# A change to a kernel

A Trainium2 kernel in raw Bass. Each change is traced through the code before it is run; then its result is given, and at the end why.

## The inputs

From the reference program:

~~~python
kernel_name = 'mk_decoder_postln_d2_seqx_r8_653d2b'
~~~

The reference program's inputs, by name, type and shape:

~~~text
x: float32 [4, 256, 256]
ctx_512: float32 [4, 256, 64]
L0_attn_q_a_w: float32 [256, 192]
L0_attn_q_a_ln_w: float32 [192]
L0_attn_q_b_w: float32 [192, 6144]
L0_attn_kv_a_w: float32 [256, 128]
L0_attn_kv_a_ln_w: float32 [64]
L0_attn_kv_b_w: float32 [64, 8192]
L0_attn_o_w: float32 [4096, 256]
L0_xattn_Wq: float32 [64, 64]
L0_xattn_Wk: float32 [64, 64]
L0_xattn_gamma_raw: float32 []
L0_ffn_Wr: float32 [256, 7]
L0_ffn_br: float32 [7]
L0_ffn_gate_bias: float32 [7]
L0_ffn_Wup: float32 [7, 256, 256]
L0_ffn_bup: float32 [7, 256]
L0_ffn_Wgate: float32 [7, 256, 256]
L0_ffn_bgate: float32 [7, 256]
L0_ffn_Wdown: float32 [7, 256, 256]
L0_ffn_bdown: float32 [7, 256]
L0_ffn_Wsu: float32 [256, 256]
L0_ffn_bsu: float32 [256]
L0_ffn_Wsg: float32 [256, 256]
L0_ffn_bsg: float32 [256]
L0_ffn_Wsd: float32 [256, 256]
L0_ffn_bsd: float32 [256]
L1_attn_Wqkv: float32 [256, 768]
L1_attn_bqkv: float32 [768]
L1_attn_Wout: float32 [256, 256]
L1_attn_bout: float32 [256]
L1_xattn_W_k: float32 [64, 64]
L1_xattn_b_k: float32 [64]
L1_xattn_ln_gamma: float32 [256]
L1_xattn_ln_beta: float32 [256]
L1_ffn_w_gate: float32 [1024, 256]
L1_ffn_w_up: float32 [1024, 256]
L1_ffn_w_down: float32 [256, 1024]
~~~

## The kernel

This version passes the check below. Parts that the changes do not touch are left out, as marked.

~~~python
from contextlib import ExitStack
import numpy as np
import concourse.bass as bass
from concourse import mybir
F32 = mybir.dt.float32
F32R = mybir.dt.float32r
U32 = mybir.dt.uint32
I32 = mybir.dt.int32
ALU = mybir.AluOpType
ACT = mybir.ActivationFunctionType
AX = mybir.AxisListType.X
P = 128
B, S, D = 4, 256, 256
T = B * S
NT = T // P
TB = S // P
DC = D // P
HALF = 512
NHALF = T // HALF
TH = HALF // P
CTX = 64
NH, QLR, KVLR, DR, DN, DV = 32, 192, 64, 64, 128, 128
QREST = QLR - P
DQK = DN + DR
GH = 4
NG = NH // GH
NEG = -1.0e30
Q0 = KVLR + DR
TOPK = int(S * 0.3)
ROUNDS = (TOPK - 1) // 8 + 1
E_ROUTED = 7
NE = E_ROUTED + 1
H1, HD1 = 16, 16
HS1 = 32
HEADS_PER_TILE = P // HD1
G1 = H1 // GH
HID = 1024
HT = HID // P
MT = 2
NU = NHALF * HT // MT
LN_EPS = 1e-5
SCALE0 = float(DQK) ** -0.5
SCALE1 = float(HD1) ** -0.5
RSQRT_SEED, NEWTON_STEPS = float(0x5F3759DF), 3
U_EXPERT, U_QKV, U_FFN = NG, NG + NE, NG + NE + 1
N_UNITS = U_FFN + NU
class Pair:
    def __init__(self, hi, lo):
        self.hi, self.lo = hi, lo
    def __getitem__(self, key):
        return Pair(self.hi[key], self.lo[key])
def plain(ap):
    return ap.bitcast(F32)
class Signal:
    def __init__(self, sem, keys):
        self.sem = sem
        self.at = {key: n + 1 for n, key in enumerate(keys)}
    def __getitem__(self, key):
        return self.sem, self.at[key]
class Own:
    def __init__(self, sem):
        self.sem, self.n = sem, 0
    def __call__(self, ins):
        ins.then_inc(self.sem, 1)
        self.n += 1
        return self.sem, self.n
    @property
    def now(self):
        return self.sem, self.n
class Waits:
    def __init__(self, engine):
        self.engine, self.seen = engine, {}
    def wait_ge(self, sem, value):
        if self.seen.get(id(sem), 0) < value:
            self.engine.wait_ge(sem, value)
            self.seen[id(sem)] = value
class Turns:
    def __init__(self):
        self.place, self.before, self.latest = {}, {}, {}
    def take(self, turn, place):
        self.place[turn], self.before[turn] = place, self.latest.get(place)
        self.latest[place] = turn
class Ring:
    def __init__(self, turns, places):
        self.turns, self.places, self.n = turns, places, 0
    def take(self, turn):
        self.turns.take(turn, self.places[self.n % len(self.places)])
        self.n += 1
def attention_group(b, g):
    return [[("q", b, g)], [("qT", b, g)], [("s", b, g, 0)], [("s", b, g, 1), ("norm", b, g, 0)],
            [("norm", b, g, 1), ("pT", b, g, 0)], [("pT", b, g, 1)], [("pv", b, g)], [("out", b, g)]]
def group_weights(g):
    return [[("w_q", g)], [("w_v", g)]]
def learned_adjacency():
    steps = [[("adj_gate",), ("adj_qk", 0)], [("adj_qk", 1)]]
    for b in range(B):
        steps += [[("adj_sim", b)]] + [[("adj_top", b, k)] for k in range(ROUNDS)]
        steps += [[("adj_mask", b, i)] for i in range(TB)] + [[("adj_T", b)]]
    return steps
def after_attention(b):
    return [[("att_stats", b)], [("att_mix", b)], [("mix_norm", b)], [("xT", "experts", b)],
            [("route_gate", b)], [("route_soft", b)], [("route_T", b)], [("route_bias", b)]]
def expert(e, h):
    return [[("e_u", e, h)], [("e_gate", e, h)], [("e_split", e, h)], [("e_down", e, h)]]
def after_experts(h):
    return ([[("exp_stats", h)], [("exp_norm", h)]] + [[]] * (2 * h)
            + [[("xT", "attn1", 2 * h + i)] for i in range(2)])
def project_qkv(b):
    return [[("qkv", b)], [("qkvT", b)]]
def attention1_group(b, g):
    return [[("mask1", b, g)], [], [("s1", b, g, 0)], [("s1", b, g, 1), ("norm1", b, g, 0)],
            [("norm1", b, g, 1), ("pT1", b, g, 0)], [("pT1", b, g, 1)], [("pv1", b, g)], [("out1", b, g)]]
def bilinear(b):
    parts = [("xT", "bilinear", b)], [("bi_kv", b)], [("bi_sim", b)]
    middle = [sum(parts, [])] if b == B - 1 else list(parts)
    return ([[("bi_stats", b)], [("bi_norm", b)]] + middle
            + [[("sim_stats", b)], [("sim_norm", b)], [("sim_max", b)], [("sim_exp", b)], [("sim_mix", b)],
               [("ffn_norm", b)], [("xT", "ffn", b)]])
def ffn(h, m):
    return [[("f_up", h, m)], [("f_split", h, m)], [("f_down", h, m)]]
def after_ffn(h):
    return [[("out_stats", h)], [("out_norm", h)]]
def make_plan():
    plan = [("down", 0), ("down_scale", 0), ("down", 1), ("w_q", 0), ("w_v", 0), ("down_scale", 1), ("down_T",)]
    background, done = [learned_adjacency(), [[("ctx_tok",)], [("ctx_T",)]]], set(plan)
    follow = {("w_v", NG - 2): [[("router_in",)]]}
# ... lines 127 to 134 left out
    def run(steps):
        for step in steps:
            while not all(n in done for n in needs.get(step, ())):
                advance()
            plan.append(step)
            done.add(step)
            if step in follow:
                background.append(list(follow[step]))
    def advance():
        for task in list(background):
            if task:
                run(task.pop(0))
            else:
                background.remove(task)
# ... lines 149 to 171 left out
    running, wait = [], 0
# ... lines 173 to 188 left out
PLAN = make_plan()
def stages(*names):
    return [step for step in PLAN if step[0] in names]
def build(nc, a, out_dram):
    with ExitStack() as ctx:
        write_program(nc, ctx, a, out_dram)
def write_program(nc, ctx, a, out_dram):
    def room(side="left"):
        stack = ctx.enter_context(ExitStack())
        def sb(name, shape, dt=F32):
            return stack.enter_context(nc.sbuf_tensor(name, shape, dt, side=side))
        return stack, sb
    def several(sb, name, n, shape, dt=F32):
        return [sb(f"{name}{i}", shape, dt) for i in range(n)]
    def pair(sb, name, shape):
        return Pair(sb(name + "_hi", shape, F32R), sb(name + "_lo", shape, F32R))
    def pairs(sb, name, n, shape):
        return [pair(sb, f"{name}{i}", shape) for i in range(n)]
    bank = [ctx.enter_context(nc.psum_tensor(f"bank{i}", [P, 512], F32)) for i in range(8)]
    _, sb = room()
    ident = sb("identity", [P, P])
    iota = sb("iota", [P, NE])
    x = sb("x", [P, NT, D])
    y = sb("y", [P, NT, D])
    xT = sb("xT_plain", [P, DC, T])
    xT_pair = pair(sb, "xT", [P, DC, T])
    qaT = xT_pair
    ctxT = sb("ctxT", [CTX, T])
    adjacency = sb("adjacency", [P, NT, D])
    kv_tok = sb("kv_tok", [P, NT, CTX])
    kvT = sb("kvT", [CTX, T])
    probs = several(sb, "probs", 8, [P, 2 * S])
    probsT = several(sb, "probsT", 6, [P, 2 * S])
    soft = several(sb, "soft", 14, [P, 3, 2])
    RAW, SPLIT = GH * (QLR + 2 * KVLR + D) + 2 * GH * DR, 3 * DC * D
# ... lines 224 to 234 left out
    rt_stat = several(sb, "rt_stat", 3, [P, TB, NE])
    probs_e = sb("probs_e", [P, NT, NE])
    probs_eT = several(sb, "probs_eT", 2, [NE, S])
    stat = several(sb, "stat", 5, [P, 3, 2 * TH])
    bn = several(sb, "bn", 5, [P, TH, 8])
    b_qkv = sb("b_qkv", [P, 3 * D])
    w_out1 = sb("w_out1", [P, G1, D])
    b_out1 = sb("b_out1", [P, D])
    ln_rows = sb("ln_rows", [P, 2, S])
# ... lines 244 to 246 left out
    heads0, sb = room()
    key_tok = sb("key_tok", [P, NT, KVLR + DR])
    ctx_pair = pairs(sb, "ctx_pair", 2, [P, 2, S])
    front0, sb0 = room()
# ... lines 251 to 263 left out
    kv_ln = sb("kv_ln", [P, KVLR])
    low = sb("low", [P, NT, Q0 + QLR + QREST])
    sums = sb("sums", [P, NHALF, 2, TH])
    square = sb("square", [P, 2, QLR])
    rope_tmp = sb("rope_tmp", [P, 2, NT, DR])
    start.close()
    q_tok = several(sb0, "q_tok", 3, [P, GH, P])
# ... lines 271 to 277 left out
    _, sb = room()
    v_tok = several(sb, "v_tok", 2, [P, TB, H1, HS1])
    qT1 = several(sb, "qT1", 2, [P, H1 // HEADS_PER_TILE, S])
    kT1 = several(sb, "kT1", 2, [P, H1 // HEADS_PER_TILE, S])
# ... lines 282 to 293 left out
    for name, *k in PLAN:
# ... lines 295 to 297 left out
        elif name == "down_T":
            for h in range(NHALF):
                for c in range(2):
                    banks.take(("qaT", h, c), 2 * c + h)
                banks.take(("keyT", h), 6 + h)
        elif name == "w_q":
            trans.take(("absorb", *k))
        elif name == "w_v":
# ... lines 306 to 366 left out
    def signal(name, keys):
        names.append(name)
        return Signal(ctx.enter_context(nc.semaphore(name)), list(keys))
    def keys(name, *tails):
        every = [tuple(k) for n, *k in PLAN if n == name]
        for tail in tails:
            every = [k + (t,) for k in every for t in tail]
        return every
    def heads(name):
        return [(b, g, 2 * half + i) for n, b, g, half in stages(name) for i in range(2)]
    tiles_of = {h: range(h * TH, (h + 1) * TH) for h in range(NHALF)}
    low_ready = signal("low_ready", range(NT))
    lowT_ready = signal("lowT_ready", [k for h in range(NHALF) for k in ((h, 0), (h, 1), (h, "key"))])
    absorbed = signal("absorbed", keys("w_q"))
    vo_ready = signal("vo_ready", keys("w_v"))
    q_ready = signal("q_ready", keys("q", range(TB)))
    qT_ready = signal("qT_ready", keys("qT", range(TB)))
    scored = signal("scored", heads("s"))
# ... lines 385 to 406 left out
    f_down_ready = signal("f_down_ready", keys("f_down"))
    low_even = signal("low_even", range(0, NT, 2))
    q_scaled = signal("q_scaled", range(NT))
    lowT_hi = signal("lowT_hi", [k for h in range(NHALF) for k in ((h, 0), (h, 1), (h, "key"))])
    rot_hi = signal("rot_hi", keys("w_q"))
    abs_hi = signal("abs_hi", keys("w_q"))
    vo_hi = signal("vo_hi", keys("w_v"))
    q_lat = signal("q_lat", keys("q", range(TB)))
# ... lines 415 to 449 left out
        elif name in ("f_up", "f_down") and k[1] % MT == MT - 1:
            u = k[0] * (HT // MT) + k[1] // MT + 2
            if u < NU:
                splits[step] = [(U_FFN + u, i) for i in ((0, 1) if name == "f_up" else (2,))]
    split_order = []
    for step in PLAN:
        split_order += ["router"] if step[0] == "router_in" else splits.get(step, [])
    split_hi = signal("split_hi", split_order)
    split_lo = signal("split_lo", split_order)
    low_odd = signal("low_odd", range(1, NT, 2))
    squared = signal("squared", range(NT))
    low_rsqrt = signal("low_rsqrt", range(NHALF))
    key_lat = signal("key_lat", range(NT))
    qaT_lo = signal("qaT_lo", [(h, c) for h in range(NHALF) for c in range(2)])
    rot_rest = signal("rot_rest", keys("w_q"))
    abs_rest = signal("abs_rest", keys("w_q"))
    vo_lo = signal("vo_lo", keys("w_v"))
    rope_parts = signal("rope_parts", keys("q", range(TB)))
    top = signal("top", [k + (r,) for k in heads("s") for r in range(2)])
    inverse = signal("inverse", heads("norm"))
    ctx_lo = signal("ctx_lo", keys("pv"))
    y_added = signal("y_added", keys("out"))
    adj_masked = signal("adj_masked", keys("adj_mask"))
    adj_done = signal("adj_done", keys("adj_T"))
    kv_tok_done = signal("kv_tok_done", [0])
    xT_lo = signal("xT_lo", [k for k in keys("xT") if k[0] != "bilinear"])
    seeded = signal("seeded", [s for s in PLAN if s in in_stat.place and s[0] != "down" and s != ("out_stats", 1)])
    x_normed = signal("x_normed", [(n, b) for n, *k in stages("att_mix", "mix_norm", "exp_norm", "bi_norm", "sim_norm",
                                                              "ffn_norm", "out_norm")
                                   for b in ([2 * k[0], 2 * k[0] + 1] if n in ("exp_norm", "out_norm") else k)])
    route_added = signal("route_added", keys("route_gate"))
    route_shifted = signal("route_shifted", keys("route_soft"))
    route_probs = signal("route_probs", keys("route_soft"))
    route_T_copied = signal("route_T_copied", keys("route_T"))
    route_done = signal("route_done", keys("route_bias"))
    e_u_lo = signal("e_u_lo", keys("e_u", range(DC)))
    e_g_lo = signal("e_g_lo", keys("e_split", range(DC)))
    e_added = signal("e_added", keys("e_down", range(TH)))
    qk_biased = signal("qk_biased", keys("qkv", range(TB)))
    qk_sin = signal("qk_sin", keys("qkv", range(TB)))
    v_biased = signal("v_biased", keys("qkv"))
    top1 = signal("top1", [k + (r,) for k in heads("s1") for r in range(2)])
    inverse1 = signal("inverse1", heads("norm1"))
    normed1_dve = signal("normed1_dve", heads("norm1"))
    y1_added = signal("y1_added", range(B))
    bi_max = signal("bi_max", keys("sim_max"))
    f_mult = signal("f_mult", keys("f_up"))
    f_g_lo = signal("f_g_lo", keys("f_split"))
    y2_added = signal("y2_added", [(h, i) for h in range(NHALF) for i in range(2)])
    key_rot = signal("key_rot", range(NHALF))
    q_twice = signal("q_twice", range(NT))
    rot_lo = signal("rot_lo", keys("w_q"))
    q_rot = signal("q_rot", keys("q", range(TB)))
    normed = signal("normed", heads("norm"))
    newton = signal("newton", [k for k in seeded.at])
    zeroed = signal("zeroed", ["w_out1", "router", "v_tok"])
    gated = signal("gated", keys("e_gate", range(DC)))
    qk_roped = signal("qk_roped", keys("qkv", range(TB)))
    masked_q = signal("masked_q", keys("mask1"))
    normed1 = signal("normed1", heads("norm1"))
    ln_scaled = signal("ln_scaled", keys("sim_norm"))
    own_dve, own_pool = (ctx.enter_context(nc.semaphore(n)) for n in ("own_dve", "own_pool"))
    names += ["own_dve", "own_pool"]
    def dma_semaphore(name):
        names.append(name)
        return ctx.enter_context(nc.semaphore(name))
    loaded = {n: dma_semaphore(f"loaded_{n}") for n in
              ("xT", "low", "const", "identity", "x", "ctx", "xattn", "attn1", "router")}
    raw_loaded = [[dma_semaphore(f"raw{i}_{part}") for part in "ab"] for i in range(2)]
    stored = [dma_semaphore(f"stored{b}") for b in range(B)]
    N_LOADS = {"xT": 1, "low": 2, "const": 4, "identity": 1, "x": 1, "ctx": 1, "xattn": 6, "attn1": 7 + GH, "router": 10}
    def landed(name):
        return loaded[name], 16 * N_LOADS[name]
    UNIT_LOADS = [(5, 2)] * NG + [(3, 0)] * NE + [(1, 0)] + [(3, 0)] * NU
    def raw_landed(n, part=0):
        return raw_loaded[n % 2][part], 16 * sum(UNIT_LOADS[m][part] for m in range(n % 2, n + 1, 2))
    def group_raw(g):
        t = w_raw[g % 2]
        cuts = np.cumsum([0, GH * QLR, GH * KVLR, 2 * GH * DR, GH * KVLR, GH * D])
        nope, k_lat, rot, v_lat, o = (t[:, int(m):int(n)] for m, n in zip(cuts[:-1], cuts[1:]))
        return (nope.rearrange("p (h q) -> p h q", h=GH), k_lat.rearrange("p (h d) -> p h d", h=GH),
                rot.rearrange("p (c h d) -> p c h d", c=2, h=GH), v_lat.rearrange("p (h d) -> p h d", h=GH),
                o.rearrange("p (h n) -> p h n", h=GH))
    N_Q = 2 * GH * P
    def group_q(g):
        w = w_split[g % 2]
        return Pair(*(t[:, 0:N_Q].rearrange("p (c h d) -> p c h d", c=2, h=GH) for t in (w.hi, w.lo)))
    def group_out(g):
        w = w_split[g % 2]
        return Pair(*(t[:, N_Q:].rearrange("p (j n) -> p j n", n=D) for t in (w.hi, w.lo)))
    def expert_view(t):
        return t[:, 0:SPLIT].rearrange("p (i c n) -> p i c n", i=3, c=DC)
    def expert_w(e):
        w = w_split[(U_EXPERT + e) % 2]
        return Pair(expert_view(w.hi), expert_view(w.lo))
    def qkv_view(t):
        return t[:, 0:SPLIT].rearrange("p (c n) -> p c n", c=DC)
    def qkv_w():
        w = w_split[U_QKV % 2]
        return Pair(qkv_view(w.hi), qkv_view(w.lo))
    N_GU = 2 * DC * MT * P
    def ffn_view(t):
        return (t[:, 0:N_GU].rearrange("p (i c n) -> p i c n", i=2, c=DC),
                t[:, N_GU:N_GU + MT * D].rearrange("p (m n) -> p m n", n=D))
    def ffn_w(u):
        w = w_split[(U_FFN + u) % 2]
        return [Pair(hi, lo) for hi, lo in zip(ffn_view(w.hi), ffn_view(w.lo))]
    def split_part(unit, i):
        raw, w = w_raw[unit % 2], w_split[unit % 2]
        if unit < U_QKV:
            return expert_view(raw)[:, i, :, :], Pair(expert_view(w.hi)[:, i, :, :], expert_view(w.lo)[:, i, :, :])
        if unit == U_QKV:
            return qkv_view(raw), Pair(qkv_view(w.hi), qkv_view(w.lo))
        views = [ffn_view(t) for t in (raw, w.hi, w.lo)]
        src, hi, lo = (v[0][:, i, :, :] if i < 2 else v[1] for v in views)
        return src, Pair(hi, lo)
    def split_room(unit, i):
        if unit < U_EXPERT + 2:
            g = NG - 2 + unit - U_EXPERT
            return [q_ready[B - 1, g, TB - 1] if i < 2 else out_ready[B - 1, g]]
        if unit < U_QKV:
            e = unit - U_EXPERT - 2
# ... lines 572 to 578 left out
    def batch_tiles(b):
        return range(TB * b, TB * b + TB)
    def cols(b):
        return slice(b * S, (b + 1) * S)
    def bank_left(turn):
# ... lines 584 to 586 left out
        return {
            "qaT": lambda: qaT_lo[tuple(k)], "keyT": lambda: lowT_hi[k[0], "key"],
            "absorb": lambda: abs_rest[tuple(k)], "vo": lambda: vo_lo[tuple(k)],
            "q": lambda: qT_copied[tuple(k)], "s": lambda: top[(*k, 1)], "pT": lambda: pT_copied[tuple(k)],
# ... lines 591 to 607 left out
    def bank_of(turn):
        return bank[banks.place[turn]]
    def bank_free(turn):
        before = banks.before[turn]
        return [] if before is None else [bank_left(before)]
    def probs_free(turn):
        before = in_probs.before[turn]
        if before is None:
            return []
        name, *k = before
        return {
            "s": lambda: [pT_ready[tuple(k)]], "s1": lambda: [pT1_ready[tuple(k)]],
            "e_u": lambda: [e_u_lo[tuple(k)], gated[tuple(k)]], "e_gate": lambda: [e_g_lo[tuple(k)]],
            "qk": lambda: [qkvT_ready[tuple(k)]], "f_up": lambda: [f_g_lo[tuple(k)]],
        }[name]()
    def probsT_free(turn):
        before = in_probsT.before[turn]
        if before is None:
            return []
        name, *k = before
        return [pv_ready[tuple(k)] if name == "pT" else pv1_ready[tuple(k)] if name == "pT1" else qk_roped[k[0], TB - 1]]
    def soft_free(turn):
        before = in_soft.before[turn]
        if before is None:
            return []
        return [normed[before[1:]] if before[0] == "s" else normed1[before[1:]]]
    def xT_room(tag, b):
        if tag == "experts":
            return q_ready[b, NG - 1, TB - 1]
        if tag == "attn1":
            return e_u_ready[NE - 1, b // 2, DC - 1]
        return v_ready[b,]
# ... lines 640 to 642 left out
        def __init__(self, n, every):
            self.n, self.every = n, list(every)
            self.at = {k: i for i, k in enumerate(self.every)}
        def place(self, *k):
            return self.at[k] % self.n
        def free(self, signal, *k, tail=()):
            i = self.at[k] - self.n
            return [] if i < 0 else [signal[self.every[i] + tail]]
# ... lines 651 to 656 left out
    def tensor_program(t):
        w = Waits(t)
        def mm(out, lhsT, rhs, start=True, stop=True, shared=False):
            return t.matmul(out, lhsT, rhs, start=start, stop=stop, skip_group_check=shared)
        def mm3(out, lhsT, rhs, start=True, stop=True, shared=False):
            mm(out, lhsT.hi, rhs.hi, start, False, shared)
            mm(out, lhsT.hi, rhs.lo, False, False, shared)
            return mm(out, lhsT.lo, rhs.hi, False, stop, shared)
        def mm3_chunks(out, terms):
            for c, (lhsT, rhs) in enumerate(terms):
                last = mm3(out, lhsT, rhs, c == 0, c == len(terms) - 1)
            return last
        def transpose(out, in_):
            rows = in_.shape[0]
            return t.transpose(out, in_, ident[0:rows, 0:rows])
        def wait_bank(turn):
            for s in bank_free(turn):
                w.wait_ge(*s)
            return bank_of(turn)
        for name, *k in PLAN:
            if name == "down":
                h, = k
                for tile in tiles_of[h]:
                    w.wait_ge(*landed("xT"))
                    w.wait_ge(*landed("low"))
                    out = wait_bank(("low", tile))[:, 0:Q0 + QLR]
                    mm(out, xT[:, 0, tile * P:(tile + 1) * P], w_down0[:, 0, :], True, False)
                    mm(out, xT[:, 1, tile * P:(tile + 1) * P], w_down0[:, 1, :], False, True).then_inc(low_ready.sem, 1)
            elif name == "down_T":
                w.wait_ge(*landed("identity"))
                for h in range(NHALF):
                    for c in range(2):
                        out = wait_bank(("qaT", h, c))
                        for i, tile in enumerate(tiles_of[h]):
                            w.wait_ge(*q_scaled[tile])
                            w.wait_ge(*q_twice[tile])
                            ins = transpose(out[:, i * P:(i + 1) * P], low[:, tile, Q0 + c * P:Q0 + (c + 1) * P])
                        ins.then_inc(lowT_ready.sem, 1)
                    w.wait_ge(*key_rot[h])
                    out = wait_bank(("keyT", h))
                    for i, tile in enumerate(tiles_of[h]):
                        w.wait_ge(*key_lat[tile])
                        ins = transpose(out[:, i * P:(i + 1) * P], key_tok[:, tile, :])
                    ins.then_inc(lowT_ready.sem, 1)
            elif name == "w_q":
                g, = k
                nope, k_lat, _, _, _ = group_raw(g)
                w.wait_ge(*raw_landed(g, 0))
                out = wait_bank(("absorb", g))[:, :].rearrange("p (c h d) -> p c h d", c=2, h=GH)
                for i in range(GH):
                    mm(out[:, 0, i, :], nope[:, i, 0:P], k_lat[:, i, :])
                    for at in (0, QREST):
                        ins = mm(out[at:at + QREST, 1, i, :], nope[:, i, P:], k_lat[:, i, :], shared=True)
                ins.then_inc(absorbed.sem, 1)
            elif name == "w_v":
                g, = k
                _, _, _, v_lat, o = group_raw(g)
                w.wait_ge(*raw_landed(g, 1))
                out = wait_bank(("vo", g))
                for i in range(GH):
                    ins = mm(out[i % 2 * KVLR:(i % 2 + 1) * KVLR, i // 2 * D:(i // 2 + 1) * D],
                             v_lat[:, i, :], o[:, i, :], shared=True)
                ins.then_inc(vo_ready.sem, 1)
            elif name == "q":
                b, g = k
                w_q = group_q(g)
                w.wait_ge(*rot_lo[g,])
                w.wait_ge(*rot_rest[g,])
                w.wait_ge(*abs_rest[g,])
                w.wait_ge(*qaT_lo[NHALF - 1, 1])
                for i, tile in enumerate(batch_tiles(b)):
                    out = wait_bank(("q", b, g, i))[:, :]
                    at = slice(tile * P, (tile + 1) * P)
                    mm3(out, qaT[:, 0, at], w_q[:, 0, :, :], True, False)
                    mm(out, qaT.hi[:, 1, at], w_q.hi[:, 1, :, :], False, False)
                    mm(out, qaT.lo[0:QREST, 1, at], w_q.hi[0:QREST, 1, :, :], False, True).then_inc(q_ready.sem, 1)
            elif name == "qT":
                b, g = k
                for i in range(TB):
                    w.wait_ge(*q_lat[b, g, i])
                    w.wait_ge(*q_rot[b, g, i])
                    src = q_tok[q_tok_place(b, g, i)]
                    for h in range(GH):
                        ins = transpose(bank_of(("q", b, g, i))[:, h * P:(h + 1) * P], src[:, h, :])
                    ins.then_inc(qT_ready.sem, 1)
            elif name == "s":
                b, g, half = k
                w.wait_ge(*qT_copied[b, g, TB - 1])
                w.wait_ge(*lowT_hi[NHALF - 1, "key"])
                q, keys_b = qT[qT_place(b, g)], keyT[:, cols(b)]
                for h in (2 * half, 2 * half + 1):
                    out = wait_bank(("s", b, g, h))
                    mm(out[:, 0:S], q[:, h, P:S], keys_b)
                    mm(out[:, S:S + P], q[:, h, 0:P], keys_b[:, 0:P]).then_inc(scored.sem, 1)
            elif name == "pT":
                b, g, half = k
                for h in (2 * half, 2 * half + 1):
                    p = probs[in_probs.place["s", b, g, h]]
                    w.wait_ge(*normed[b, g, h])
                    out = wait_bank(("pT", b, g, h))
                    transpose(out[:, 0:P], p[:, S:S + P])
                    transpose(out[:, P:2 * P], p[:, 0:P])
                    transpose(out[:, 2 * P:3 * P], p[:, P:S]).then_inc(pT_ready.sem, 1)
            elif name == "pv":
                b, g = k
                t0, t1 = batch_tiles(b)
                w.wait_ge(*key_lat[NT - 1])
                bank_pv = wait_bank(("pv", b, g))
                for h in range(GH):
                    out = bank_pv[h % 2 * KVLR:(h % 2 + 1) * KVLR, h // 2 * S:(h // 2 + 1) * S]
                    p = probsT[in_probsT.place["pT", b, g, h]]
                    w.wait_ge(*pT_copied[b, g, h])
                    mm(out, key_tok[:, t0, 0:KVLR], p[:, 0:S], True, False, True)
                    mm(out[:, P:S], key_tok[:, t1, 0:KVLR], p[:, S:S + P], False, True, True).then_inc(pv_ready.sem, 1)
            elif name == "out":
                b, g = k
                c, w_out = ctx_pair[ctx_place(b, g)], group_out(g)
                w.wait_ge(*ctx_lo[b, g])
                w.wait_ge(*vo_lo[g,])
                out = wait_bank(("out", b, g))
                for i in range(TB):
                    ins = mm3_chunks(out[:, i * D:(i + 1) * D],
                                     [(c[:, j, i * P:(i + 1) * P], w_out[:, j, :]) for j in range(2)])
                ins.then_inc(out_ready.sem, 1)
            elif name == "adj_qk":
                i, = k
                w.wait_ge(*landed("xattn"))
                w.wait_ge(*landed("ctx"))
                for h in range(NHALF):
                    out = wait_bank(("adj_qk", i, h))[0:CTX, :]
                    mm(out, w_qk_x[:, i, :], ctxT[:, h * HALF:(h + 1) * HALF]).then_inc(adj_qk_ready.sem, 1)
            elif name == "adj_sim":
                b, = k
                w.wait_ge(*adj_qk_copied[1, NHALF - 1])
                for i, tile in enumerate(batch_tiles(b)):
                    out = wait_bank(("adj_sim", b, i))[:, 0:S]
                    mm(out, qk_x[:, 0, tile * P:(tile + 1) * P], qk_x[:, 1, cols(b)]).then_inc(sim_ready.sem, 1)
            elif name == "adj_T":
                b, = k
# ... lines 796 to 802 left out
            elif name == "ctx_tok":
                w.wait_ge(*landed("xattn"))
                w.wait_ge(*landed("ctx"))
                out = wait_bank(("ctx_tok",))[:, :].rearrange("p (t d) -> p t d", d=CTX)
                for tile in range(NT):
                    ins = mm(out[:, tile, :], ctxT[:, tile * P:(tile + 1) * P], w_kv_x[:, :])
                ins.then_inc(ctx_ready.sem, 1)
            elif name == "ctx_T":
                for h in range(NHALF):
                    out = wait_bank(("ctx_T", h))[0:CTX, :]
                    mm(out, w_kv_x[:, :], ctxT[:, h * HALF:(h + 1) * HALF]).then_inc(ctx_ready.sem, 1)
            elif name == "xT":
                tag, b = k
# ... lines 816 to 822 left out
            elif name == "route_gate":
                b, = k
                w.wait_ge(*split_lo["router"])
                w.wait_ge(*xT_lo["experts", b])
                out = wait_bank(("route_gate", b))[:, 0:TB * NE].rearrange("p (t e) -> p t e", e=NE)
# ... lines 828 to 838 left out
            elif name == "route_bias":
                b, = k
                w.wait_ge(*route_T_copied[b,])
                w.wait_ge(*landed("router"))
                out = wait_bank(("route_bias", b))
                for i in range(TB):
                    ins = mm(out[:, i * D:(i + 1) * D], probs_eT[b % 2][:, i * P:(i + 1) * P], b_down[:, :])
                ins.then_inc(route_ready.sem, 1)
            elif name == "e_u":
# ... lines 848 to 896 left out
            elif name == "s1":
# ... lines 898 to 901 left out
                for h in (2 * half, 2 * half + 1):
                    out = wait_bank(("s1", b, g, h))
                    for i in range(TB):
                        ins = mm(out[:, i * S:(i + 1) * S], qm[:, h, i * P:(i + 1) * P], keys_b)
                    ins.then_inc(scored1.sem, 1)
            elif name == "pT1":
# ... lines 908 to 917 left out
            elif name == "pv1":
# ... lines 919 to 921 left out
                for h in range(GH):
                    p = probsT[in_probsT.place["pT1", b, g, h]]
                    w.wait_ge(*pT1_copied[b, g, h])
                    for j in range(TB):
                        ins = mm(bank_pv[h * HS1:(h + 1) * HS1, 0:S], v_tok[b % 2][:, j, g * GH + h, :],
                                 p[:, j * S:(j + 1) * S], j == 0, j == TB - 1, True)
                    ins.then_inc(pv1_ready.sem, 1)
            elif name == "out1":
# ... lines 930 to 934 left out
                for i in range(TB):
                    ins = mm(bank_of(("out1", b, 0))[:, i * D:(i + 1) * D], ctx1[ctx1_place(b, g)][:, i * P:(i + 1) * P],
                             w_out1[:, g, :], g == 0 and i == 0, g == G1 - 1, True)
                ins.then_inc(out1_ready.sem, 1)
            elif name == "bi_kv":
# ... lines 940 to 943 left out
                for c in range(DC):
                    ins = mm(out, kv_tok[:, TB * b + c, :], xT[:, c, cols(b)], c == 0, c == DC - 1)
                ins.then_inc(bi_kv_ready.sem, 1)
            elif name == "bi_sim":
# ... lines 948 to 951 left out
                for i in range(TB):
                    ins = mm(out[:, i * S:(i + 1) * S], outT[b % 2][:, i * P:(i + 1) * P], kvT[:, cols(b)])
                ins.then_inc(bi_sim_ready.sem, 1)
            elif name == "f_up":
# ... lines 956 to 965 left out
            elif name == "f_down":
# ... lines 967 to 972 left out
                for i in range(TH):
                    if m == 0 and i % 2 == 0:
                        wait_bank(("f_down", h, i // 2))
                    ins = mm3(bank_of(("f_down", h, i // 2))[:, i % 2 * D:(i % 2 + 1) * D], gp[:, i * P:(i + 1) * P],
                              w_dn[:, m % MT, :], m == 0 and i % 2 == 0, m == HT - 1, True)
                ins.then_inc(f_down_ready.sem, 1)
    def scalar_program(s):
        w = Waits(s)
        def copy(out, in_, **kw):
            return s.activation(out, in_, ACT.Copy, **kw)
        for step in PLAN:
# ... lines 984 to 989 left out
            elif name == "down_scale":
# ... lines 991 to 993 left out
                for i, tile in enumerate(tiles_of[h]):
                    w.wait_ge(*q_twice[tile])
                    q = low[:, tile, Q0:Q0 + QLR]
                    copy(q, q, scale=r[:, i:i + 1]).then_inc(q_scaled.sem, 1)
            elif name == "down_T":
                w.wait_ge(*landed("const"))
                for h in range(NHALF):
                    at = slice(h * HALF, (h + 1) * HALF)
                    for c in range(2):
                        w.wait_ge(*lowT_ready[h, c])
                        copy(qaT.hi[:, c, at], bank_of(("qaT", h, c))[:, :], scale=q_ln[:, c:c + 1]).then_inc(lowT_hi.sem, 1)
                    w.wait_ge(*lowT_ready[h, "key"])
                    copy(keyT[:, at], bank_of(("keyT", h))[:, :]).then_inc(lowT_hi.sem, 1)
            elif name == "w_q":
                g, = k
                _, _, rot, _, _ = group_raw(g)
                w_q = group_q(g)
                w.wait_ge(*raw_landed(g, 0))
                if g >= 2:
                    w.wait_ge(*out_ready[B - 1, g - 2])
                copy(w_q.hi[:, :, :, KVLR:], rot).then_inc(rot_hi.sem, 1)
                w.wait_ge(*absorbed[g,])
                out = bank_of(("absorb", g))[:, :].rearrange("p (c h d) -> p c h d", c=2, h=GH)
                copy(w_q.hi[:, :, :, 0:KVLR], out).then_inc(abs_hi.sem, 1)
            elif name == "w_v":
                g, = k
                w.wait_ge(*vo_ready[g,])
                copy(group_out(g).hi, bank_of(("vo", g))[:, :].rearrange("p (j n) -> p j n", n=D)).then_inc(vo_hi.sem, 1)
            elif name == "q":
                b, g = k
                for i in range(TB):
                    dst = q_tok[q_tok_place(b, g, i)]
                    src = bank_of(("q", b, g, i))[:, :].rearrange("p (h d) -> p h d", d=P)
                    w.wait_ge(*q_ready[b, g, i])
                    w.wait_ge(*rope_parts[b, g, i])
                    for free in q_tok_turns.free(qT_ready, b, g, i):
# ... lines 1030 to 1096 left out
            elif name == "router_in":
                w.wait_ge(*landed("router"))
                copy(w_router.hi[:, :, :], w_router_in[:, :, :]).then_inc(split_hi.sem, 1)
            elif name == "route_soft":
# ... lines 1101 to 1197 left out
    def vector_program(v):
        w, own = Waits(v), Own(own_dve)
        def ts(out, in0, s1, s2, op0, op1=None):
            if op1 is None:
                return v.tensor_scalar(out, in0, s1, None, op0)
            return v.tensor_scalar(out, in0, s1, s2, op0, op1)
        def tt(out, in0, in1, op):
            return v.tensor_tensor(out, in0, in1, op)
        def stt(out, in0, s, in1, op0, op1):
            return v.scalar_tensor_tensor(out=out, in0=in0, scalar=s, in1=in1, op0=op0, op1=op1)
        def seed(ve, r, src, eps):
            own(ts(ve, src, eps, None, ALU.add))
            w.wait_ge(*own.now)
            own(ts(r.bitcast(I32), ve.bitcast(I32), 1, None, ALU.logical_shift_right))
            w.wait_ge(*own.now)
            return ts(r.bitcast(I32), r.bitcast(I32), -1.0, RSQRT_SEED, ALU.mult, ALU.add)
        def newton_steps(ve, r, s):
            for _ in range(NEWTON_STEPS):
                w.wait_ge(*own.now)
                own(stt(s, r, -0.5, r, ALU.mult, ALU.mult))
                w.wait_ge(*own.now)
                own(tt(s, s, ve, ALU.mult))
                w.wait_ge(*own.now)
                last = stt(r, s, 1.5, r, ALU.add, ALU.mult)
                if _ < NEWTON_STEPS - 1:
                    own(last)
            return last
# ... lines 1225 to 1241 left out
        def normalise(step, tiles):
            place = in_stat.place[step]
            if step in seeded.at:
                w.wait_ge(*newton[step])
            else:
                w.wait_ge(*own.now)
            for i, (dst, src) in enumerate(tiles):
                ins = ts(dst, src, bn[place][:, i, 6:7], stat[place][:, 1, i:i + 1], ALU.subtract, ALU.mult)
                if i % TB == TB - 1:
                    ins.then_inc(x_normed.sem, 1)
        def maxima(name, b, g, h):
            regions, scale, sig, ready = ((SCORES0, SCALE0, top, scored) if name == "s" else (SCORES1, SCALE1, top1, scored1))
            p, st = probs[in_probs.place[name, b, g, h]], soft[in_soft.place[name, b, g, h]]
            w.wait_ge(*ready[b, g, h])
            for free in probs_free((name, b, g, h)) + soft_free((name, b, g, h)):
                w.wait_ge(*free)
            for r, (at, mask) in enumerate(regions):
                v.tensor_tensor_reduce(out=p[:, at], in0=bank_of((name, b, g, h))[:, at], in1=mask, scale=-scale,
                                       scalar=3.0e38, op0=ALU.add, op1=ALU.min,
                                       accum_out=st[:, 0, r:r + 1]).then_inc(sig.sem, 1)
        def batch_rows(t, b):
            return t[:, TB * b:TB * b + TB, :]
        def two(t):
            return t[:, :].rearrange("p (t d) -> p t d", d=D)
        rows_of_sim, gate_ready = {}, []
        for step in PLAN:
# ... lines 1268 to 1299 left out
            elif name == "down_T":
                for h in range(NHALF):
                    at = slice(h * HALF, (h + 1) * HALF)
                    for c in range(2):
                        n = (P, QREST)[c]
                        w.wait_ge(*lowT_hi[h, c])
                        stt(qaT.lo[0:n, c, at], bank_of(("qaT", h, c))[0:n, :], q_ln[0:n, c:c + 1],
                            plain(qaT.hi[0:n, c, at]), ALU.mult, ALU.subtract).then_inc(qaT_lo.sem, 1)
            elif name == "w_q":
                g, = k
                _, _, rot, _, _ = group_raw(g)
                w_q = group_q(g)
                w.wait_ge(*rot_hi[g,])
                twice = w_q.hi[QREST:, 1, :, KVLR:]
                tt(twice, rot[QREST:, 1, :, :], plain(twice), ALU.subtract).then_inc(rot_rest.sem, 1)
                out = bank_of(("absorb", g))[:, :].rearrange("p (c h d) -> p c h d", c=2, h=GH)
                w.wait_ge(*abs_hi[g,])
                tt(w_q.lo[:, 0, :, 0:KVLR], out[:, 0, :, :], plain(w_q.hi[:, 0, :, 0:KVLR]), ALU.subtract)
                twice = w_q.hi[QREST:, 1, :, 0:KVLR]
                tt(twice, out[QREST:, 1, :, :], plain(twice), ALU.subtract).then_inc(abs_rest.sem, 1)
            elif name == "w_v":
                g, = k
                w_out = group_out(g)
                w.wait_ge(*vo_hi[g,])
                tt(w_out.lo, bank_of(("vo", g))[:, :].rearrange("p (j n) -> p j n", n=D), plain(w_out.hi),
                   ALU.subtract).then_inc(vo_lo.sem, 1)
            elif name == "q":
                b, g = k
                for i in range(TB):
# ... lines 1329 to 1332 left out
                    sin_hi = rope0[:, i, 1, hd:DR].unsqueeze(1).to_broadcast([P, GH, hd])
                    w.wait_ge(*q_ready[b, g, i])
                    for free in rope_turns.free(q_rot, b, g, i):
                        w.wait_ge(*free)
# ... lines 1337 to 1357 left out
            elif name == "pv":
                b, g = k
                c = ctx_pair[ctx_place(b, g)]
                w.wait_ge(*ctx_hi[b, g])
                tt(c.lo[:, :, :], bank_of(("pv", b, g))[:, :].rearrange("p (a s) -> p a s", s=S), plain(c.hi[:, :, :]),
                   ALU.subtract).then_inc(ctx_lo.sem, 1)
            elif name == "out":
# ... lines 1365 to 1406 left out
            elif name == "ctx_tok":
                w.wait_ge(*ctx_ready["tok"])
                w.wait_ge(*landed("xattn"))
                tt(kv_tok[:, :, :], bank_of(("ctx_tok",))[:, :].rearrange("p (t d) -> p t d", d=CTX),
                   kv_bias_row[:, :].unsqueeze(1).to_broadcast([P, NT, CTX]), ALU.add).then_inc(kv_tok_done.sem, 1)
            elif name == "xT":
                tag, b = k
                if tag != "bilinear":
                    w.wait_ge(*xT_hi[tag, b])
                    tt(xT_pair.lo[:, :, cols(b)], bank_of(("xT", tag, b))[:, :].rearrange("p (c s) -> p c s", s=S),
                       plain(xT_pair.hi[:, :, cols(b)]), ALU.subtract).then_inc(xT_lo.sem, 1)
            elif name == "att_stats":
                b, = k
# ... lines 1420 to 1436 left out
            elif name == "route_gate":
# ... lines 1438 to 1441 left out
                w.wait_ge(*route_ready[step])
                w.wait_ge(*landed("router"))
                if b >= 3:
                    w.wait_ge(*route_probs[b - 3,])
# ... lines 1446 to 1493 left out
            elif name == "e_u":
                e, h = k
                up = u_pair[u_place(e, h)]
                for i in range(DC):
                    w.wait_ge(*e_u_copied[e, h, i])
                    tt(up.lo[:, i, :], probs[in_probs.place["e_u", e, h, i]][:, :], plain(up.hi[:, i, :]),
                       ALU.subtract).then_inc(e_u_lo.sem, 1)
            elif name == "e_split":
                e, h = k
                gp = g_pair[u_place(e, h)]
                for j in range(DC):
                    w.wait_ge(*e_g_hi[e, h, j])
                    tt(gp.lo[:, j, :], probs[in_probs.place["e_gate", e, h, j]][:, :], plain(gp.hi[:, j, :]),
                       ALU.subtract).then_inc(e_g_lo.sem, 1)
            elif name == "e_down":
# ... lines 1509 to 1525 left out
            elif name == "qkv":
# ... lines 1527 to 1543 left out
                w.wait_ge(*v_ready[b,])
                w.wait_ge(*zeroed["v_tok"])
                if b >= 2:
                    w.wait_ge(*pv1_ready[b - 2, G1 - 1, GH - 1])
                for i in range(TB):
                    ins = tt(v_tok[b % 2][:, i, :, 0:HD1],
                             bank_of(("v", b))[:, i * D:(i + 1) * D].rearrange("p (h d) -> p h d", d=HD1),
                             b_qkv[:, 2 * D:].rearrange("p (h d) -> p h d", d=HD1), ALU.add)
# ... lines 1552 to 1601 left out
            elif name == "f_split":
                h, m = k
                w.wait_ge(*f_g_hi[h, m])
                tt(g1_pair[m % 2].lo[:, :], probs[in_probs.place["f_up", h, m]][:, :], plain(g1_pair[m % 2].hi[:, :]),
                   ALU.subtract).then_inc(f_g_lo.sem, 1)
            elif name == "f_down":
# ... lines 1608 to 1616 left out
                h, = k
                w.wait_ge(*y2_added[h, 1])
                statistics(step, [y[:, t, :] for t in tiles_of[h]])
            elif name == "out_norm":
                h, = k
                normalise(("out_stats", h), [(x[:, t, :], y[:, t, :]) for t in tiles_of[h]])
    def pool_program(g_):
        w, own = Waits(g_), Own(own_pool)
        def ts(out, in0, s1, s2, op0, op1):
            return g_.tensor_scalar(out, in0, s1, s2, op0, op1)
        def tt(out, in0, in1, op):
            return g_.tensor_tensor(out, in0, in1, op)
        def newton_steps(step):
            place, n = in_stat.place[step], len(tiles_of[0]) if step[0] in ("exp_stats", "out_stats") else TB
            ve, r, s_ = (stat[place][:, j, 0:n] for j in range(3))
            w.wait_ge(*seeded[step])
            for i in range(NEWTON_STEPS):
                own(tt(s_, r, r, ALU.mult))
                w.wait_ge(*own.now)
                own(tt(s_, s_, ve, ALU.mult))
                w.wait_ge(*own.now)
                own(ts(s_, s_, -0.5, 1.5, ALU.mult, ALU.add))
                w.wait_ge(*own.now)
                if i < NEWTON_STEPS - 1:
                    own(tt(r, r, s_, ALU.mult))
                    w.wait_ge(*own.now)
                else:
                    tt(r, r, s_, ALU.mult).then_inc(newton.sem, 1)
        for step in PLAN:
            name, *k = step
            if name == "down":
                h, = k
                tiles = tiles_of[h]
                for tile in tiles:
                    w.wait_ge(*(low_odd if tile % 2 else low_even)[tile])
                w.wait_ge(*landed("const"))
                at, hd = slice(tiles[0], tiles[0] + TH), DR // 2
                rot = low[:, at, KVLR:Q0].rearrange("p (b t) d -> p b t d", t=TB)
                cos_part, sin_part = (rope_tmp[:, i, at, :].rearrange("p (b t) d -> p b t d", t=TB) for i in range(2))
                row = [[rope0[:, :, j, lo_:hi_].unsqueeze(1).to_broadcast([P, TH // TB, TB, hi_ - lo_])
                        for lo_, hi_ in ((0, DR), (0, hd), (hd, DR))] for j in range(2)]
                own(tt(cos_part, rot, row[0][0], ALU.mult))
                own(tt(sin_part[:, :, :, 0:hd], rot[:, :, :, hd:DR], row[1][1], ALU.mult))
                own(tt(sin_part[:, :, :, hd:DR], rot[:, :, :, 0:hd], row[1][2], ALU.mult))
                w.wait_ge(*own.now)
                tt(key_tok[:, at, KVLR:].rearrange("p (b t) d -> p b t d", t=TB), cos_part, sin_part,
                   ALU.add).then_inc(key_rot.sem, 1)
            elif name == "down_scale":
                h, = k
                r = stat[in_stat.place["down", h]][:, 1, :]
                w.wait_ge(*low_rsqrt[h])
                for i, tile in enumerate(tiles_of[h]):
                    ts(low[:, tile, Q0 + QLR:], low[:, tile, Q0 + P:Q0 + QLR], r[:, i:i + 1], 1.0, ALU.mult,
                       ALU.mult).then_inc(q_twice.sem, 1)
            elif name == "down_T":
                g_.memset(w_out1[:, :, :], 0.0).then_inc(zeroed.sem, 1)
            elif name == "w_q":
                g, = k
                _, _, rot, _, _ = group_raw(g)
                w_q = group_q(g)
                w.wait_ge(*rot_hi[g,])
                tt(w_q.lo[:, 0, :, KVLR:], rot[:, 0, :, :], plain(w_q.hi[:, 0, :, KVLR:]), ALU.subtract).then_inc(rot_lo.sem, 1)
            elif name == "q":
                b, g = k
                for i in range(TB):
                    rp = rope_buf[rope_turns.place(b, g, i)]
                    w.wait_ge(*rope_parts[b, g, i])
                    for free in q_tok_turns.free(qT_ready, b, g, i):
                        w.wait_ge(*free)
                    tt(q_tok[q_tok_place(b, g, i)][:, :, KVLR:], rp[:, 0, :, :], rp[:, 1, :, :], ALU.add).then_inc(q_rot.sem, 1)
            elif name == "norm":
                b, g, half = k
                for h in (2 * half, 2 * half + 1):
                    p, st = probs[in_probs.place["s", b, g, h]], soft[in_soft.place["s", b, g, h]]
                    w.wait_ge(*inverse[b, g, h])
                    for r, (at, _) in enumerate(SCORES0):
                        ins = ts(p[:, at], p[:, at], st[:, 2, r:r + 1], 1.0, ALU.mult, ALU.mult)
                    ins.then_inc(normed.sem, 1)
            elif name == "norm1":
                b, g, half = k
                for h in (2 * half, 2 * half + 1):
                    p, st = probs[in_probs.place["s1", b, g, h]], soft[in_soft.place["s1", b, g, h]]
                    w.wait_ge(*inverse1[b, g, h])
                    ts(p[:, S:2 * S], p[:, S:2 * S], st[:, 2, 1:2], 1.0, ALU.mult, ALU.mult).then_inc(normed1.sem, 1)
            elif name == "router_in":
                own(g_.memset(w_router_in[:, :, :], 0.0))
                g_.memset(router_rows[:, :, :], 0.0).then_inc(zeroed.sem, 1)
                w.wait_ge(*split_hi["router"])
                tt(w_router.lo[:, :, :], w_router_in[:, :, :], plain(w_router.hi[:, :, :]), ALU.subtract).then_inc(split_lo.sem, 1)
            elif name == "e_gate":
                e, h = k
                for j in range(DC):
                    sl, u = probs[in_probs.place["e_gate", e, h, j]], probs[in_probs.place["e_u", e, h, j]]
                    w.wait_ge(*e_silu[e, h, j])
                    w.wait_ge(*e_u_copied[e, h, j])
                    tt(sl[:, :], sl[:, :], u[:, :], ALU.mult).then_inc(gated.sem, 1)
            elif name == "qkv":
                b, = k
                if b == 0:
                    w.wait_ge(*x_normed["exp_norm", 0])
                    g_.memset(v_tok[0][...], 0.0)
                    g_.memset(v_tok[1][...], 0.0).then_inc(zeroed.sem, 1)
                r0, r1 = (probsT[in_probsT.place[n, b]][:, :].rearrange("p (h d) -> p h d", d=HD1) for n in ("cos", "sin"))
                for i in range(TB):
                    qk = probs[in_probs.place["qk", b, i]][:, :].rearrange("p (h d) -> p h d", d=HD1)
                    w.wait_ge(*qk_biased[b, i])
                    for free in [qk_roped[b, i - 1]] if i else probsT_free(("cos", b)):
                        w.wait_ge(*free)
                    own(tt(r0, qk, rope1[:, i, 0, :].unsqueeze(1).to_broadcast([P, 2 * H1, HD1]), ALU.mult))
                    w.wait_ge(*own.now)
                    w.wait_ge(*qk_sin[b, i])
# ... lines 1728 to 1748 left out
            for unit, i in splits.get(step, ()):
                src, dst = split_part(unit, i)
                w.wait_ge(*split_hi[unit, i])
                for free in split_room(unit, i):
                    w.wait_ge(*free)
                tt(dst.lo, src, plain(dst.hi), ALU.subtract).then_inc(split_lo.sem, 1)
    def sync_program(q):
        w = Waits(q)
        def load(name, pairs):
            for dst, src in pairs:
                q.dma_start(dst, src).then_inc(loaded[name], 16)
        def load_unit(n):
            part_a, part_b = raw_loaded[n % 2]
            if n < U_EXPERT:
# ... lines 1763 to 1766 left out
                q.dma_start(rot[:, 0, :, :], a["w_rot"][0:P, h, :]).then_inc(part_a, 16)
                for at in (0, QREST):
                    q.dma_start(rot[at:at + QREST, 1, :, :], a["w_rot"][P:QLR, h, :]).then_inc(part_a, 16)
                q.dma_start(v_lat, a["w_v_latT"][:, h, :]).then_inc(part_b, 16)
                q.dma_start(o, a["w_o"][:, h, :]).then_inc(part_b, 16)
# ... lines 1772 to 1801 left out
        for step in PLAN:
            name, *k = step
            if name == "down_T":
                w.wait_ge(*zeroed["w_out1"])
                src = a["L1_attn_Wout"].rearrange("(g j r) n -> j r g n", j=GH, r=HD1)
                load("attn1", [(b_qkv[:, :], a["L1_attn_bqkv"].partition_broadcast(P)),
# ... lines 1808 to 1811 left out
                               (ln_rows[:, 1, :], a["L1_xattn_ln_beta"].partition_broadcast(P))]
                     + [(w_out1[j * HS1:j * HS1 + HD1, :, :], src[j]) for j in range(GH)])
            elif name == "w_v":
                g, = k
# ... lines 1816 to 1819 left out
            elif name == "router_in":
                w.wait_ge(*zeroed["router"])
                load("router", [(w_router_in[:, :, 0:E_ROUTED], a["L0_ffn_Wr"].rearrange("(c p) n -> p c n", p=P)),
                                (router_rows[:, 0, 0:E_ROUTED], a["L0_ffn_br"].partition_broadcast(P)),
                                (router_rows[:, 1, 0:E_ROUTED], a["L0_ffn_gate_bias"].partition_broadcast(P)),
# ... lines 1825 to 1847 left out
def rope_table(n, dim):
    inv = (1.0 / np.float32(10000.0) ** (np.arange(0, dim, 2, dtype=np.float32) / np.float32(dim))).astype(np.float32)
    angle = np.arange(n, dtype=np.float32)[:, None] * inv
    cos, sin = np.cos(angle).astype(np.float32), np.sin(angle).astype(np.float32)
    return np.stack([np.concatenate([cos, cos], 1), np.concatenate([-sin, sin], 1)], 1)
# ... lines 1853 to 1857 left out
    def by_tile(t):
        return np.ascontiguousarray(t.reshape(TB, P, *t.shape[1:]).swapaxes(0, 1))
# ... lines 1860 to 1868 left out
def layouts(w):
    q_b = w["L0_attn_q_b_w"].reshape(QLR, NH, DQK)
    kv_b = w["L0_attn_kv_b_w"].reshape(KVLR, NH, DN + DV)
    out = {
# ... lines 1873 to 1880 left out
        "q_ln": np.stack([w["L0_attn_q_a_ln_w"][0:P], np.tile(w["L0_attn_q_a_ln_w"][P:QLR], 2)], 1),
# ... lines 1882 to 1901 left out
def kernel(**inputs):
# ... lines 1903 to 1906 left out
    arrays = {k: np.ascontiguousarray(v) for k, v in arrays.items()}
    nc = bacc.Bacc("TRN2", target_bir_lowering=False, num_devices=1)
    aps = {k: nc.dram_tensor("in_" + k, v.shape, mybir.dt.from_np(v.dtype), kind="ExternalInput").ap()
           for k, v in arrays.items()}
    out = nc.dram_tensor("out", (B, S, D), F32, kind="ExternalOutput").ap()
# ... lines 1912 to 1915 left out
~~~

## The check

Each version is built for the chip and then run in the instruction-level simulator with its race detector on. The run must end, and the outputs must be finite and agree with the reference within bounds. A version can fail by a data race, a semaphore race, a deadlock, NaN or inf, wrong values, a read of memory that it has not written, or a refusal by the build. The simulator fills memory that was never written with NaN and refuses most reads of bytes that still belong to an earlier tile.

## Change 1, to the kernel above

~~~diff
--- before.py
+++ after.py
@@ -502,7 +502,7 @@
     q_rot = signal("q_rot", keys("q", range(TB)))
     normed = signal("normed", heads("norm"))
     newton = signal("newton", [k for k in seeded.at])
-    zeroed = signal("zeroed", ["w_out1", "router", "v_tok"])
+    zeroed = signal("zeroed", ["qaT", "w_out1", "router", "v_tok"])
     gated = signal("gated", keys("e_gate", range(DC)))
     qk_roped = signal("qk_roped", keys("qkv", range(TB)))
     masked_q = signal("masked_q", keys("mask1"))
@@ -724,12 +724,13 @@
                 w.wait_ge(*rot_rest[g,])
                 w.wait_ge(*abs_rest[g,])
                 w.wait_ge(*qaT_lo[NHALF - 1, 1])
+                w.wait_ge(*zeroed["qaT"])
                 for i, tile in enumerate(batch_tiles(b)):
                     out = wait_bank(("q", b, g, i))[:, :]
                     at = slice(tile * P, (tile + 1) * P)
                     mm3(out, qaT[:, 0, at], w_q[:, 0, :, :], True, False)
                     mm(out, qaT.hi[:, 1, at], w_q.hi[:, 1, :, :], False, False)
-                    mm(out, qaT.lo[0:QREST, 1, at], w_q.hi[0:QREST, 1, :, :], False, True).then_inc(q_ready.sem, 1)
+                    mm(out, qaT.lo[:, 1, at], w_q.hi[:, 1, :, :], False, True).then_inc(q_ready.sem, 1)
             elif name == "qT":
                 b, g = k
                 for i in range(TB):
@@ -1669,6 +1670,7 @@
                     ts(low[:, tile, Q0 + QLR:], low[:, tile, Q0 + P:Q0 + QLR], r[:, i:i + 1], 1.0, ALU.mult,
                        ALU.mult).then_inc(q_twice.sem, 1)
             elif name == "down_T":
+                g_.memset(plain(qaT.lo[QREST:, 1, :]), 0.0).then_inc(zeroed.sem, 1)
                 g_.memset(w_out1[:, :, :], 0.0).then_inc(zeroed.sem, 1)
             elif name == "w_q":
                 g, = k
~~~

### Trace

1. Hunks.
- Hunk 1: `zeroed` gains key "qaT" in front; values become qaT=1, w_out1=2, router=3, v_tok=4.
- Hunk 2: TensorE step "q" waits on `zeroed["qaT"]`; the last matmul reads `qaT.lo[:, 1, at]` and `w_q.hi[:, 1, :, :]` on 128 partitions instead of 64.
- Hunk 3: GpSimd step "down_T" adds `memset(plain(qaT.lo[QREST:, 1, :]), 0.0)` with an increment of `zeroed`, ahead of the `w_out1` memset.

2. Semaphore counts. All increments of `zeroed` are on GpSimd, in plan order: down_T gives 1 (qaT) and 2 (w_out1), router_in gives 3, qkv with b == 0 gives 4. The waiters use keys: sync waits `zeroed["w_out1"]` = 2 and `zeroed["router"]` = 3, VectorE waits `zeroed["v_tok"]` = 4, TensorE waits for 1. Four increments match four keys.

3. Can value 1 be met by the wrong increment? The two memsets are adjacent on GpSimd with no wait between. The Trainium skill, GPSIMD Engine Reference, gives each core its own in-order stream and counts an instruction complete only when all eight cores are done. It warns that the next instruction is not held back, which concerns reads across cores; these two memsets write different tensors and read nothing. Each core ends the first memset before the second, so the second cannot be complete while the first is not. Values 1 and 2 keep their meaning.

4. Deadlock? The new memset has no wait of its own. Before it on GpSimd stand down 0, down_scale 0, down 1, w_q 0 (waits `rot_hi[0]`), down_scale 1. None of these waits on a "q" step, so TensorE's new wait adds no cycle.

5. Who else touches `xT_lo[64:128, 1, :]` before the memset? `qaT = xT_pair`, allocated by the first `room()`, which lives to the end. VectorE's down_T writes `qaT.lo[0:n, c, at]` with n = 128 for c = 0 and n = QREST = 64 for c = 1. Partitions 64..127 of c = 1 are disjoint from both. The "down" matmuls read `xT` ("xT_plain"), another tensor. The memset is the first access to those bytes.

6. Readers after it. In "q" (0,0): tiles 0 and 1, columns 0:128 and 128:256. In b = 2: columns 512:768. In b = 3, g = 7: columns 768:1024. The memset covers all 1024 columns. The lower half is covered by `qaT_lo[NHALF - 1, 1]` = 4, the upper half by `zeroed` >= 1.

7. The later writer. VectorE's "xT" step writes `xT_pair.lo[:, :, cols(b)]` on all partitions after `xT_hi[tag, b]`. `xT_room("experts", b)` returns `q_ready[b, NG - 1, TB - 1]`, the increment attached to the changed matmul itself, which follows the `zeroed` wait. The ScalarE lines that use `xT_room` are left out; the same gate already had to protect the read of partitions 0..63.

8. The wider moving operand. `w_q.hi[64:128, 1]` is already read by the preceding matmul `mm(out, qaT.hi[:, 1, at], w_q.hi[:, 1, :, :])`, after `rot_rest` and `abs_rest`. Those bytes are written and finite. The added product is 0 times a finite residual, so the sum is unchanged. Shapes: stationary [128, 128], moving [128, 4×128 = 512], one bank, flags unchanged.

9. Legality of the memset operand. SBUF, start partition 64, 64 partitions, contiguous 1024 fp32: legal for GpSimd. The dtype remains: `xT_lo` is declared F32R, and the matmul reads it as float32r, but the memset writes through `plain`, which is `ap.bitcast(F32)`. Is a float32 write into a float32r matmul operand accepted? Every printed writer of a hi or lo tile writes the F32R view: `copy(qaT.hi...)`, `stt(qaT.lo...)`, `tt(dst.lo, ...)`. `plain` appears only on inputs. The existing printed memsets (`w_out1`, `w_router_in`, `router_rows`, `v_tok`) go to F32 tensors. The Trainium skill, DMA: Bandwidth & Descriptors, states that a float32r destination always casts, so float32r is a format that its producer makes. On an engine write through a float32 view, the Trainium skill does not say. The value 0.0 needs no rounding, so a fault here could only be a build check on the producer's dtype. The build lines in `kernel` are left out. This point stays open.

10. Weighing. Races, counts, deadlock, unwritten reads and values close in steps 2 to 8. The one open fault is a refusal of the float32-typed writer of a float32r operand, and no printed line or stated rule establishes it. The riskiest new access is the matmul read of `qaT.lo[64:128, 1, at]`, ordered by `w.wait_ge(*zeroed["qaT"])`. The forecast is a pass, with a build refusal as the real alternative.

Verdict before the run: it passes the check (chance of passing: 57 in 100).

### Result

The version failed with a data race.

~~~text
RaceCondition: Serialization hazard (Pool instruction with Q7 core 4 writing SBUF partitions 64-79 then Pool instruction with Q7 core 0 writing SBUF partitions 64-79): the earlier instruction is Pool instruction #22 and engine Pool is only synchronized with Pool instructions through #16 when the current instruction issues; two Q7 cores both reading, or both writing, the same 16 SBUF partitions at the same time can corrupt data and hang the Pool engine (seen on trn2 hardware). Make the Pool engine wait for the earlier instruction's completion before it issues the current one.
Earlier instruction:
I-11546 :  PL TensorScalarPtr out=[dt.float32@low_set+3008:[[3072, 128], [1, 64]]] in=[dt.float32@low_set+2944:[[3072, 128], [1, 64]], dt.float32@stat1_set+11:[[24, 128], [1, 1]], 1] op0=AluOpType.mult reverse0=False op1=AluOpType.mult reverse1=False apply_transpose=False is_tensor_scalar_addr=False is_scalar_tensor_tensor=False is_tensor_tensor_scan=False negate_second_output=False  update:S[q_twice]++1
Current instruction:
I-11547 :  PL Memset out=[dt.float32@xT_lo_set+132096:[[2048, 64], [1, 1024]]] mode=Const constant=0  update:S[zeroed]++1
~~~

## Trying a fix

The message says that core 0 in the new memset and core 4 in the earlier `ts` both write partitions 64-79. Cores are counted from an operand's start partition, so `qaT.lo[QREST:, 1, :]` gives its first sixteen partitions to core 0. The earlier instruction is `down_scale` 1: `stat1` offset 11 is 8 + 3, hence tile 7, which increments `q_twice`. No wait separates it from the added memset. The next line, the `w_out1` memset from partition 0, has the same slip in reverse: core 4 may write 64-79 while core 0 still does. The repair has to supply completion waits on both sides, on Pool itself. `q_twice[NT - 1]` and `zeroed["qaT"]` already mark those completions, so no semaphore or VectorE order changes.

~~~diff
--- before.py
+++ after.py
@@ -1671,5 +1671,7 @@
                        ALU.mult).then_inc(q_twice.sem, 1)
             elif name == "down_T":
+                w.wait_ge(*q_twice[NT - 1])
                 g_.memset(plain(qaT.lo[QREST:, 1, :]), 0.0).then_inc(zeroed.sem, 1)
+                w.wait_ge(*zeroed["qaT"])
                 g_.memset(w_out1[:, :, :], 0.0).then_inc(zeroed.sem, 1)
             elif name == "w_q":
~~~

The eighth `q_twice` increment belongs to instruction #22, and `zeroed` at 1 is the new memset's own completion, so both neighbours of the shifted operand are separated from it. Both increments come from earlier Pool instructions, hence no deadlock, and no count changes. The remaining risk is the float32-typed write into a float32r operand, should a later check refuse it; the run having reached the race detector weighs against that. A pass is likely. Chance of passing: 87 in 100.

The patched version passed the check.

The run confirms that the patched version passes; it was not run on a chip. The patch cures the reported pair: GpSimd now waits for the last `down_scale` instruction before the new memset. The second wait, before the `w_out1` memset, was not tested alone. The change is kept whole. The printed code shows no other place to mend.

## Why change 1 failed

The deciding rule comes from the message: two Q7 cores must not both write, or both read, the same 16 partitions at once, even in different tensors (`low`, `xT_lo`). It reports corruption and hangs on trn2 hardware. In the original kernel the next instruction was the `w_out1` memset on 128 partitions from partition 0, so each partition group kept its core and no wait was needed.

The trace in hindsight. No step tested the memset against the GpSimd instruction directly before it. Step 4 listed `down_scale` 1 only for deadlock. Step 9 passed the operand with "start partition 64, 64 partitions, contiguous 1024 fp32: legal for GpSimd", without asking which cores serve an operand that starts at partition 64. Step 3 set aside the warning that the next instruction is not held back as one "which concerns reads across cores", because the two memsets "write different tensors and read nothing"; neither reason excludes this hazard. Its argument that each core ends the first memset before the second concerns only the counts, and the message does not touch it. Step 10 was false where it said that "Races, counts, deadlock, unwritten reads and values close in steps 2 to 8" and that "The one open fault is a refusal"; its "riskiest new access", the matmul read, was not the fault.

The printed code showed the cue: `qaT.lo[QREST:, 1, :]` is the only printed GpSimd compute operand with a non-zero start partition, and it stands between two 128-partition instructions with no wait.

The counts in steps 2, 6 and 8 hold. The one open suspicion, a build refusal of the float32 write through `plain`, was no fault: the patched version keeps that line and passes the check.

To carry over. When a change adds a GpSimd compute instruction or moves the start partition of one of its operands, count the cores from each operand's start partition.
